# A change to a kernel

A Trainium2 kernel in raw Bass. Each change is traced through the code before it is run; then its result is given, and at the end why.

## The inputs

From the reference program:

~~~python
kernel_name = 'mk_conv_preact_d4_conv_nchw512_r2_067964'
~~~

The reference program's inputs, by name, type and shape:

~~~text
x: float32 [256, 256, 7, 7]
L0_conv_labels: int32 [256]
L0_conv_weight: float32 [42871, 256, 1, 1]
L0_conv_bias: float32 [42871]
L1_conv_w_qkv: float32 [768, 256, 1, 1]
L1_conv_w_dw: float32 [768, 1, 5, 5]
L1_conv_w_pw: float32 [768, 16, 1, 1]
L1_conv_w_proj: float32 [256, 512, 1, 1]
L1_conv_bn_gamma: float32 [256]
L1_conv_bn_beta: float32 [256]
L1_conv_bn_mean: float32 [256]
L1_conv_bn_var: float32 [256]
L2_conv_weight: float32 [1, 32, 1, 1]
L2_conv_bias: float32 [1, 32, 1, 1]
L2_conv_one: float32 [1, 32, 1]
L2_conv_zero: float32 [1, 32, 1]
L2_conv_theta: float32 [1, 2, 1, 1]
L2_conv_scale: float32 [1]
L3_conv_Wq: float32 [32, 256]
L3_conv_Wk: float32 [32, 256]
L3_conv_Wv: float32 [256, 256]
L3_conv_gamma: float32 [1]
~~~

## The kernel

This version passes the check below. Parts that the changes do not touch are left out, as marked.

~~~python
C = 256
HW = 7
S = HW * HW
NB = 16
YB = HW * NB
COLS = S * NB
HALF = COLS // 2
KT = C // 128
GS = 8
D = 16
MT = 6
TAPS = 5
PR = 2 * S
# ... lines 14 to 23 left out
def setup_phase(nc, bass, mybir, ins, W, n_classes):
# ... lines 25 to 27 left out
    AX = mybir.AxisListType
    ctx = ExitStack()
    with ctx:
        def sb(name, shape, dt=f32):
            return ctx.enter_context(nc.sbuf_tensor(name, shape, dt))
# ... lines 33 to 75 left out
        loads = [
# ... lines 77 to 79 left out
            (W["ident"][:, :], ins["c_ident"]), (W["image_of"][:, :], ins["c_image_of"]),
# ... lines 81 to 85 left out
            (W["gamma"][:, :], ins["gamma"].partition_broadcast(128)),
        ]
        conv_split = 32
        def conv_product(eng, g):
            v4 = dwx[:, :, :].rearrange("p (g y) x -> p g (y x)", g=48)
            eng.tensor_tensor(
                W["conv"][:, g:g + 8, :].rearrange("p g (k o) -> p g k o", o=D),
                v4[:, g:g + 8, :].unsqueeze(3).to_broadcast([XC, 8, TAPS * HW, D]),
                pw[:, g:g + 8, :].unsqueeze(2).to_broadcast([XC, 8, TAPS * HW, D]), ALU.mult).then_inc(conv_ok, 1)
        block = ctx.enter_context(nc.Block())
        @block.sync
        def _(sp):
            sp.dma_start(lab_row_i[:, :], ins["labels"].partition_broadcast(128)).then_inc(labels_in, 16)
            sp.dma_start(lab_col_i[:, :], ins["labels_by_row"]).then_inc(labels_in, 16)
            for dst, src in conv_loads:
                sp.dma_start(dst, src).then_inc(conv_loaded, 16)
            for dst, src in loads:
                sp.dma_start(dst, src).then_inc(loaded, 16)
            sp.wait_ge(loaded, 16 * len(loads))
        @block.vector
        def _(v):
# ... lines 107 to 115 left out
            for d in range(TAPS):
                for xo in range(HW):
                    flag = taps[:, d * HW + xo:d * HW + xo + 1]
                    if d == 0:
                        v.tensor_scalar(dwx[:, :, xo], dw[:, :, d], flag, None, ALU.mult).then_inc(tapped, 1)
                    else:
                        v.wait_ge(tapped, HW * (d - 1) + xo + 1)
                        v.scalar_tensor_tensor(dwx[:, :, xo], dw[:, :, d], flag, dwx[:, :, xo],
                                               ALU.mult, ALU.add).then_inc(tapped, 1)
# ... lines 125 to 129 left out
            link(v.tensor_tensor(same[:, :, :], same[:, :, :], earlier[:, :, :], ALU.mult))
            link(v.tensor_reduce(dups[:, :], same[:, :, :], AX.X, ALU.add))
# ... lines 132 to 134 left out
            for t in range(KT):
                v.tensor_scalar(place[:, t, :], iota[:, :], rank[:, t:t + 1], first[:, t:t + 1],
                                ALU.is_equal, ALU.mult).then_inc(place_ok, 1)
            v.wait_ge(found, 1)
            link(v.tensor_copy(uniq[:, :], p_uniq[:, :]))
            link(v.tensor_scalar(negative[:, :], uniq[:, :], 0.0, float(n_classes), ALU.is_lt, ALU.mult))
            link(v.tensor_tensor(wrapped[:, :], uniq[:, :], negative[:, :], ALU.add))
# ... lines 142 to 144 left out
            link(v.tensor_tensor(W["bn_scale"][:, :], bn_std[:, :], bn[:, 0, :], ALU.mult))
            link(v.tensor_tensor(bn_t[:, :], bn[:, 2, :], W["bn_scale"][:, :], ALU.mult))
# ... lines 147 to 152 left out
        def _(pe):
# ... lines 154 to 166 left out
            for u in range(KT):
                for t in range(KT):
                    mm = pe.transpose(p_w[:, t, 128 * u:128 * u + 128],
                                      rows[:, u, 128 * t:128 * t + 128], W["ident"][:, :])
            mm.then_inc(turned, 1)
        @block.gpsimd
        def _(pool):
            pool.wait_ge(loaded, 16 * len(loads))
            pool.tensor_scalar(bn_t[:, :], bn[:, 3, :], 1e-5, None, ALU.add).then_inc(bn_eps, 1)
# ... lines 176 to 188 left out
def layer_one_phase(nc, bass, mybir, ins, W, x2_out, fwd, back, chunks):
# ... lines 190 to 193 left out
    AX = mybir.AxisListType
    ctx = ExitStack()
    with ctx:
        def sb(name, shape):
            return ctx.enter_context(nc.sbuf_tensor(name, shape, f32))
# ... lines 199 to 202 left out
        xa = sb("xa", [128, KT, COLS])
        xb = sb("xb", [128, KT, COLS])
        z = sb("z", [128, KT, COLS])
        sq = sb("sq", [128, KT, COLS])
        qkv = sb("qkv", [128, MT, COLS])
        qr = sb("qr", [128, 2, COLS])
        cx = sb("cx", [XC, 2, 8, YB])
        cy = sb("cy", [XC, 2, 8, YB])
        kT = sb("kT", [PR, 2, 2, 128])
        vT = sb("vT", [PR, 2, 2, 2, HC, VC])
# ... lines 213 to 216 left out
        o = sb("o", [128, COLS])
        stat = sb("stat", [128, KT * NB])
# ... lines 219 to 227 left out
        x_in, xa_free = sem("x_in"), sem("xa_free")
# ... lines 229 to 241 left out
        stored, ones_ok = sem("stored"), sem("ones_ok")
        met_g, met_sp = sem("met_g"), sem("met_sp")
        def by_image(ap):
            return ap.rearrange("p t (s b) -> p t b s", b=NB)
# ... lines 246 to 249 left out
        def wait(eng, s, count):
            if not isinstance(count, int) or count > 0:
                eng.wait_ge(s, count)
# ... lines 253 to 256 left out
        PE_AHEAD = {3.25: [("stat", 0)], 5: [("stat", 1)], 7: [("layer0", 0)], 7.5: [("layer0", 1)],
                    8: [("layer0", 2)], 8.5: [("layer0", 3)], 9.5: [("stat", 2)], 11.25: [("stat", 3)]}
        V_AHEAD = {2: [("sum", 0)], 3.5: [("centre", 0)], 4: [("square_sum", 0)], 5: [("var", 0)],
                   6.5: [("scale", 0)], 7: [("layer0", 0)], 7.5: [("layer0", 1)], 8: [("layer0", 2)],
                   9: [("layer0", 3), ("sum", 1)], 10: [("centre", 1)], 10.5: [("square_sum", 1)],
# ... lines 262 to 266 left out
        def pe_stat(pe, it, k):
            pe.wait_ge(summed, 4 * it + k + 1)
            wait_g(pe, it, k)
            pe.matmul(p_g[:, 0:KT * NB], W["mask8"][:, :], stat[:, :], start=True, stop=True).then_inc(g_mm, 1)
# ... lines 271 to 279 left out
        def pe_layer0(pe, it, n):
# ... lines 281 to 286 left out
            for t in range(KT):
                mm = pe.matmul(p_g[:, 0:HALF], W["w_sub"][:, t, 128 * m:128 * m + 128],
                               z[:, t, HALF * h:HALF * h + HALF], start=(t == 0), stop=(t == KT - 1))
            mm.then_inc(l0_mm, 1)
        def pe_qkv(pe, it, n):
# ... lines 292 to 299 left out
            for t in range(KT):
                mm = pe.matmul(p_stream[h][:, 0:HALF], W["w_qkv"][:, t, 128 * m:128 * m + 128],
                               z[:, t, HALF * h:HALF * h + HALF], start=(t == 0), stop=(t == KT - 1))
# ... lines 303 to 325 left out
        def pe_turn(pe, it, u):
# ... lines 327 to 334 left out
            for pr in range(2):
                for i, tile in enumerate((kt, vt)):
                    rows = pair_of(qkv[:, tile, :], 2 * w + pr)
                    mm = pe.transpose(p_t[0:PR, pr, 128 * i:128 * i + 128], rows, W["ident"][:, :])
# ... lines 339 to 364 left out
        def pe_out_turn(pe, it, u):
            pe.wait_ge(on_ok, UN * it + u + 1)
            wait(pe, o_ev, UN * it + u)
            for pr in range(2):
                mm = pe.transpose(p_ot[:, pr, 0:128], oN[:, u % 2, pr, :], W["ident"][:, :])
# ... lines 370 to 372 left out
        def pe_proj(pe, it, q, n, ahead):
# ... lines 374 to 384 left out
            pe.matmul(p_stream[proj_bank(q, n)][:, 0:HALF], W["w_proj"][:, q, 128 * m:128 * m + 128],
                      o[:, HALF * h:HALF * h + HALF], start=True, stop=True).then_inc(proj_mm, 1)
        def pe_ahead(pe, it, what, n):
            if what == "stat":
# ... lines 389 to 425 left out
        def v_norm(v, it, k, what):
            n = 2 * it + k
            src = xa
            if what == "sum":
                if k == 0:
                    v.wait_ge(x_in, 16 * KT * (it + 1))
# ... lines 432 to 435 left out
                v.tensor_reduce(stat[:, :], by_image(src[:, :, :]), AX.X, ALU.add).then_inc(summed, 1)
            elif what == "centre":
                v.wait_ge(g_mm, 2 * n + 1)
                v.tensor_scalar(mean[:, :, :].rearrange("p t b -> p (t b)"), p_g[:, 0:KT * NB],
                                1.0 / (GS * S), None, ALU.mult).then_inc(mean_ok, 1)
# ... lines 441 to 447 left out
            elif what == "square_sum":
                v.wait_ge(squared, n + 1)
                v.tensor_reduce(stat[:, :], by_image(sq[:, :, :]), AX.X, ALU.add).then_inc(summed, 1)
            elif what == "var":
                v.wait_ge(g_mm, 2 * n + 2)
                v.tensor_scalar(var[:, :], p_g[:, 0:KT * NB], 1.0 / (GS * S), 1e-5,
                                ALU.mult, ALU.add).then_inc(var_ok, 1)
            else:
                v.wait_ge(rstd_ok, n + 1)
                v.tensor_tensor(by_position(z[:, :, :]), by_position(z[:, :, :]),
                                over_positions(rstd[:, :, :]), ALU.mult).then_inc(z_ok, 1)
        def v_layer0(v, it, n):
            m, h = n // 2, n % 2
            v.wait_ge(l0_mm, 4 * it + n + 1)
            cols = xa[:, m, HALF * h:HALF * h + HALF]
            v.scalar_tensor_tensor(cols, p_g[:, 0:HALF], W["b_sub"][:, m:m + 1], cols,
                                   ALU.add, ALU.add).then_inc(x1_ok, 1)
        def v_qkv(v, it, n):
# ... lines 466 to 470 left out
            v.tensor_copy(qkv[:, m, HALF * h:HALF * h + HALF], p_stream[h][:, 0:HALF]).then_inc(qkv_ev, 1)
        def v_vk(v, it, u):
            v.wait_ge(vk_mm, UN * it + u + 1)
            wait(v, out_mm, UN * it + u - 1)
            dst = vk[:, u % 2, :, :, :].rearrange("p r i n -> p (r i) n")
            src = p_vk[:, u % 2, 0:4 * VC].rearrange("p (k n) -> p k n", k=4)
            v.tensor_tensor(dst[:, :, 0:128].rearrange("p k (c n) -> p k c n", c=HC),
                            src[:, :, 0:2 * D].unsqueeze(2).to_broadcast([128, 4, HC, 2 * D]),
                            W["mask_vo"][:, 0:128].rearrange("p (c n) -> p c n", c=HC).unsqueeze(1).to_broadcast([128, 4, HC, 2 * D]),
                            ALU.mult).then_inc(vk_ev, 1)
            v.tensor_tensor(dst[:, :, 128:VO], src[:, :, 2 * D:VC].to_broadcast([128, 4, 8]),
                            W["mask_vo"][:, 128:VO].unsqueeze(1).to_broadcast([128, 4, 8]),
                            ALU.mult).then_inc(vk_ev, 1)
        def v_norm_out(v, it, u):
            v.wait_ge(out_mm, UN * it + u + 1)
            v.tensor_scalar(den[:, :, :], p_out[:, :, 128:VO], 1e-15, None, ALU.add).then_inc(den_ok, 1)
# ... lines 487 to 490 left out
            v.tensor_tensor(oN[:, u % 2, :, :].rearrange("p r (h d) -> p r h d", h=8),
                            p_out[:, :, 0:128].rearrange("p r (h d) -> p r h d", h=8),
                            rden[:, :, :].unsqueeze(3).to_broadcast([128, 2, 8, D]), ALU.mult).then_inc(on_ok, 1)
        def v_proj(v, it, q):
            for n in range(4):
# ... lines 496 to 501 left out
                cols = xb[:, m, HALF * h:HALF * h + HALF]
                v.scalar_tensor_tensor(cols, p_stream[proj_bank(q, n)][:, 0:HALF], W["bn_scale"][:, m:m + 1], cols,
                                       ALU.mult, ALU.add).then_inc(proj_ev, 1)
# ... lines 505 to 534 left out
        def a_turn(a, it, u):
            a.wait_ge(t_mm, UN * it + u + 1)
            wait(a, vk_mm, UN * it + u - 1)
            a.activation(kT[:, u % 2, :, :], p_t[0:PR, :, 0:128], ACT.Relu).then_inc(k_ev, 1)
            for i in range(2):
                a.activation(vT[:, u % 2, :, i, :, 0:2 * D],
                             p_t[0:PR, :, 128:256].rearrange("r q (c n) -> r q c n", c=HC), ACT.Copy,
                             scale=W["image_of"][:, i:i + 1]).then_inc(v_ev, 1)
        def a_out(a, it, u):
# ... lines 544 to 547 left out
            a.activation(o[:, :].rearrange("p (i b s) -> p b i s", i=2, b=8)[:, 2 * w:2 * w + 2, :, :],
                         p_ot[:, :, 0:128].rearrange("p r (i s) -> p r i s", i=2)[:, :, :, 0:S],
                         ACT.Copy).then_inc(o_ev, 1)
        def a_conv(a, it, n):
# ... lines 552 to 555 left out
            a.activation(cy[:, k % 2, 4 * f:4 * f + 4, :].rearrange("p j n -> p (j n)"),
                         p_stream[f][0:XC, 0:4 * YB],
                         ACT.Relu if ORDER[k] % 3 < 2 else ACT.Copy).then_inc(conv_ev, 1)
# ... lines 559 to 604 left out
        def sp_chunk(sp, it, ahead):
            if ahead is not None:
                for m in range(KT):
                    sp.wait_ge(xb_ok, KT * it + m + 1)
                    settle(sp, met_sp)
                    sp.dma_start(xa[:, m, :], ins["x"][ahead][:, m, :]).then_inc(x_in, 16)
# ... lines 611 to 619 left out
            sp.dma_start(x2_out[it], xb[:, :, :]).then_inc(stored, 16)
        def g_start(g, it):
# ... lines 622 to 627 left out
            wait(g, stored, 16 * it)
            g.wait_ge(centred, 2 * it + 2)
            settle(g, met_g)
            for m in range(KT):
                g.tensor_scalar(xb[:, m, :].rearrange("p (i b s) -> p s i b", i=2, b=8),
                                xa[:, m, :].rearrange("p (s i b) -> p s i b", i=2, b=8),
                                W["bn_shift"][:, m:m + 1], None, ALU.add).then_inc(xb_ok, 1)
# ... lines 635 to 646 left out
        def _(sp):
            for m in range(KT):
                sp.dma_start(xa[:, m, :], ins["x"][0][:, m, :]).then_inc(x_in, 16)
# ... lines 650 to 654 left out
            sp.wait_ge(stored, 16 * chunks)
# ... lines 656 to 668 left out
        def _(v):
            for n in range(2):
                for pr in range(2):
                    v.tensor_copy(vT[:, n, pr, :, :, 2 * D:VC].rearrange("p i c o -> p i (c o)"),
                                  W["image_of"][:, :].unsqueeze(2).to_broadcast([PR, 2, HC])).then_inc(ones_ok, 1)
            v.memset(p_out[:, :, :], 1.0).then_inc(ones_ok, 1)
            v.memset(p_ot[:, :, :], 0.0).then_inc(ones_ok, 1)
            v.wait_ge(ones_ok, 6)
            for step in V_AHEAD.values():
                for what in step:
                    v_ahead(v, 0, *what)
            for n in range(2 * MT):
                v_qkv(v, 0, n)
            v_chunk(v, 0, 1)
            for it in range(1, chunks - 1):
                v_chunk(v, it, it + 1)
            v_chunk(v, chunks - 1, None)
        @block.scalar
        def _(a):
            for k in range(2):
                a_square(a, 0, k)
            a_chunk(a, 0, 1)
            for it in range(1, chunks - 1):
                a_chunk(a, it, it + 1)
            a_chunk(a, chunks - 1, None)
        @block.gpsimd
        def _(g):
            for k in range(2):
                g_root(g, 0, k)
            g_chunk(g, 0, 1)
            for it in range(1, chunks - 1):
                g_chunk(g, it, it + 1)
            g_chunk(g, chunks - 1, None)
def gate_and_attention_phase(nc, bass, mybir, W, x2, out, ins, chunks):
    from contextlib import ExitStack
    f32 = mybir.dt.float32
    ALU = mybir.AluOpType
    ACT = mybir.ActivationFunctionType
    AX = mybir.AxisListType
    ctx = ExitStack()
    G = C // GS
    GR = 2 * G
    BH = NB // 2
    with ctx:
        def sb(name, shape):
            return ctx.enter_context(nc.sbuf_tensor(name, shape, f32))
        def ps(name, shape):
# ... lines 716 to 724 stand in the diff
        sq = [sb("sq2", [128, KT, COLS]), sb("sq3", [128, KT, COLS])]
        stat = [sb("stat2", [128, KT * NB]), sb("stat3", [128, KT * NB])]
        mean = [sb("mean2", [128, KT, NB]), sb("mean3", [128, KT, NB])]
        var = [sb("var2", [128, KT * NB]), sb("var3", [128, KT * NB])]
        rstd = [sb("rstd2", [128, KT, NB]), sb("rstd3", [128, KT, NB])]
        prod = sb("prod", [128, KT, COLS])
        gapped = sb("gapped", [128, KT, COLS])
        sel = sb("sel", [128, KT, G])
        spread = sb("spread", [GR, KT, 128])
        hot_exact = ctx.enter_context(nc.sbuf_tensor("hot_exact", [GR, HALF], mybir.dt.bfloat16))
        spread_exact = ctx.enter_context(nc.sbuf_tensor("spread_exact", [GR, KT, 128], mybir.dt.bfloat16))
        countdown = sb("countdown", [GR, HALF])
        ruler = sb("ruler", [GR, HW * BH])
        s_sb = sb("s_sb", [GR, HALF])
        hot = sb("hot", [GR, HALF])
        best = sb("best", [GR, BH])
        last = sb("last", [GR, BH])
        idx = sb("idx", [GR, BH])
        row = sb("row", [GR, BH])
        col = sb("col", [GR, BH])
        dist = sb("dist", [GR, 2, HW * BH])
        dist2 = sb("dist2", [GR, 2, HW * BH])
        gauss = sb("gauss", [GR, 2, HW * BH])
        dsum = sb("dsum", [GR, HALF])
        gap_sim = sb("gap_sim", [GR, HALF])
        sim = sb("sim", [GR, HALF])
        simsq = sb("simsq", [GR, HALF])
        gate = sb("gate", [GR, HALF])
        ssum = sb("ssum", [GR, BH])
        smean = sb("smean", [GR, BH])
        ssq = sb("ssq", [GR, BH])
        svar = sb("svar", [GR, BH])
        sstd = sb("sstd", [GR, BH])
        sinv = sb("sinv", [GR, BH])
        qv = sb("qv", [128, KT, NB])
        gapc = sb("gapc", [128, KT * NB])
        gapm = sb("gapm", [128, KT, NB])
        half_par = sb("half_par", [GR, 2])
        half_zero = sb("half_zero", [GR, 1])
        inv_scale = sb("inv_scale", [GR, 1])
        log_norm = sb("log_norm", [GR, 1])
        f_sb = sb("f_sb", [G + 2, COLS])
        g_sb = sb("g_sb", [G + 2, COLS])
        hh = sb("hh", [PR, 8, C])
        sc = sb("sc", [PR, 2, 4, PR])
        smx = sb("smx", [PR, 2, 4])
        neg_max = sb("neg_max", [PR, 2, 4])
        ssm = sb("ssm", [PR, 2, 4])
        srec = sb("srec", [PR, 2, 4])
        beta = sb("beta", [PR, 2, 4, PR])
        p_wide = ps("p_wide", [128, 2, 512])
        p_group = ps("p_group", [128, 2, 512])
        p_a = ps("p_a", [128, 2, 512])
        p_b = ps("p_b", [128, 2, 512])
        p_rows = [p_wide, p_group]
        names = """x_in xg_in stored consts met_sp met_g params logged
            sum2 g_mm2 mean2 centred2 squared2 var2 rstd2 z2 sum3 g_mm3 mean3 centred3 squared3 var3 rstd3 z3
# ... lines 782 to 788 stand in the diff
        def wait(eng, name, count):
            if not isinstance(count, int) or count > 0:
                eng.wait_ge(sems[name], count)
        def by_image(ap):
            return ap.rearrange("p t (b s) -> p t b s", b=NB)
        def over_positions(ap):
            return ap.unsqueeze(3).to_broadcast([128, KT, NB, S])
        def g_image(ap):
            return ap.rearrange("g (b s) -> g b s", b=BH)
        def g_over(ap):
            return ap.unsqueeze(2).to_broadcast([GR, BH, S])
        def by_half(ap):
            return ap.rearrange("p (i n) -> p i n", i=2)
        def rows_by_half(t):
            return p_rows[t][:, :, 0:HALF]
        def two_images(ap, n):
            return ap[:, PR * n:PR * n + PR]
        loads = [(sel[:, :, :], ins["c_sel"]), (spread[:, :, :], ins["c_spread"]),
                 (countdown[:, :], ins["c_countdown"]), (ruler[:, :], ins["c_ruler"]),
                 (g_sb[G:G + 2, :], ins["c_pair_g"]), (f_sb[G:G + 2, :], ins["c_pair_f"])]
        def v_sum(v, it, k):
            if k == 0:
                v.wait_ge(sems["x_in"], 16 * (it + 1))
# ... lines 812 to 818 stand in the diff
            done(v.tensor_scalar(mean[k][:, :, :].rearrange("p t b -> p (t b)"), p_wide[:, k, 0:KT * NB],
                                 1.0 / (GS * S), None, ALU.mult), f"mean{k + 2}")
# ... lines 821 to 827 stand in the diff
                done(v.scalar_tensor_tensor(gapc[:, :], stat[0][:, :], 1.0 / S,
                                            mean[0][:, :, :].rearrange("p t b -> p (t b)"),
                                            ALU.mult, ALU.subtract), "gapc")
        def v_square_sum(v, it, k):
            wait(v, f"squared{k + 2}", it + 1)
            if k == 0:
                wait(v, "gapc", it + 1)
            done(v.tensor_reduce(stat[k][:, :], by_image(sq[k][:, :, :]), AX.X, ALU.add), f"sum{k + 2}")
        def v_var(v, it, k):
            wait(v, f"g_mm{k + 2}", 2 * it + 2)
            done(v.tensor_scalar(var[k][:, :], p_wide[:, k, 0:KT * NB], 1.0 / (GS * S), 1e-5,
                                 ALU.mult, ALU.add), f"var{k + 2}")
        def v_scale(v, it, k):
            wait(v, f"rstd{k + 2}", it + 1)
            if k == 0:
# ... lines 843 to 849 stand in the diff
            done(ins_, name)
            wait(v, name, it + 1)
        def v_gap(v, it):
            wait(v, "rstd2", it + 1)
            wait(v, "gapc", it + 1)
            wait(v, "gapped", it)
            done(v.tensor_tensor(gapm[:, :, :].rearrange("p t b -> p (t b)"), gapc[:, :],
                                 rstd[0][:, :, :].rearrange("p t b -> p (t b)"), ALU.mult), "gapm")
        def v_hot(v, it):
            wait(v, "s_ev", it + 1)
            v_then(v, it, v.tensor_reduce(best[:, :], g_image(s_sb[:, :]), AX.X, ALU.max), "best")
            wait(v, "hot_mm", 2 * it)
            v_then(v, it, v.tensor_tensor(g_image(hot[:, :]), g_image(s_sb[:, :]), g_over(best[:, :]),
                                          ALU.is_equal), "at_best")
            v_then(v, it, v.tensor_tensor(hot[:, :], hot[:, :], countdown[:, :], ALU.mult), "counted")
            v_then(v, it, v.tensor_reduce(last[:, :], g_image(hot[:, :]), AX.X, ALU.max), "last")
            done(v.tensor_tensor(g_image(hot_exact[:, :]), g_image(hot[:, :]), g_over(last[:, :]),
                                 ALU.is_equal), "hot")
        def v_dist(v, it):
            v_then(v, it, v.tensor_scalar(idx[:, :], last[:, :], -1.0, float(S), ALU.mult, ALU.add), "idx")
            for r in range(1, HW):
                if r == 1:
                    i = v.tensor_scalar(row[:, :], idx[:, :], float(HW * r), None, ALU.is_ge)
                else:
                    i = v.scalar_tensor_tensor(row[:, :], idx[:, :], float(HW * r), row[:, :], ALU.is_ge, ALU.add)
                done(i, "row")
                wait(v, "row", (HW - 1) * it + r)
            v_then(v, it, v.scalar_tensor_tensor(col[:, :], row[:, :], -float(HW), idx[:, :],
                                                 ALU.mult, ALU.add), "col")
            for k, at in enumerate((row, col)):
                done(v.tensor_tensor(dist[:, k, :].rearrange("g (b y) -> g b y", b=BH),
                                     ruler[:, :].rearrange("g (b y) -> g b y", b=BH),
                                     at[:, :].unsqueeze(2).to_broadcast([GR, BH, HW]), ALU.subtract), "apart")
            wait(v, "apart", 2 * it + 2)
            for k in range(2):
                done(v.tensor_scalar(dist[:, k, :], dist[:, k, :], W["theta"][:, k:k + 1], None, ALU.mult), "dist")
        def v_picked(v, it):
            for t in range(KT):
                wait(v, "hot_mm", 2 * it + t + 1)
                done(v.tensor_tensor(by_half(prod[:, t, :]), by_half(z[0][:, t, :]), rows_by_half(t),
                                     ALU.mult), "picked")
            wait(v, "picked", 2 * it + 2)
            v_then(v, it, v.tensor_reduce(qv[:, :, :], by_image(prod[:, :, :]), AX.X, ALU.add), "qv")
            done(v.tensor_tensor(by_image(prod[:, :, :]), by_image(z[0][:, :, :]),
                                 over_positions(qv[:, :, :]), ALU.mult), "prod")
        def v_dsum(v, it):
            wait(v, "gauss", it + 1)
            done(v.tensor_tensor(
                dsum[:, :].rearrange("g (b x y) -> g b x y", x=HW, y=HW),
                gauss[:, 0, :].rearrange("g (b y) -> g b y", b=BH).unsqueeze(2).to_broadcast([GR, BH, HW, HW]),
                gauss[:, 1, :].rearrange("g (b x) -> g b x", b=BH).unsqueeze(3).to_broadcast([GR, BH, HW, HW]),
                ALU.add), "dsum")
        def v_sim(v, it):
            wait(v, "dsum", it + 1)
            wait(v, "sim_mm", it + 1)
            v_then(v, it, v.scalar_tensor_tensor(sim[:, :], p_group[0:GR, 0, 0:HALF], half_zero[:, 0:1],
                                                 dsum[:, :], ALU.mult, ALU.mult), "sim_max")
            wait(v, "gap_ev", it + 1)
            v_then(v, it, v.tensor_tensor(sim[:, :], sim[:, :], gap_sim[:, :], ALU.add), "sim")
            v_then(v, it, v.tensor_reduce(ssum[:, :], g_image(sim[:, :]), AX.X, ALU.add), "ssum")
            v_then(v, it, v.tensor_scalar(smean[:, :], ssum[:, :], 1.0 / S, None, ALU.mult), "smean")
            done(v.tensor_tensor(g_image(sim[:, :]), g_image(sim[:, :]), g_over(smean[:, :]),
                                 ALU.subtract), "sim_centred")
        def v_spread_of_sim(v, it):
            wait(v, "sim_squared", it + 1)
            v_then(v, it, v.tensor_reduce(ssq[:, :], g_image(simsq[:, :]), AX.X, ALU.add), "ssq")
            done(v.tensor_scalar(svar[:, :], ssq[:, :], 1.0 / (S - 1), None, ALU.mult), "svar")
        def v_context(v, it):
            wait(v, "sstd", it + 1)
            v_then(v, it, v.tensor_scalar(sstd[:, :], sstd[:, :], 1e-5, None, ALU.add), "sstd_eps")
            v_then(v, it, v.reciprocal(sinv[:, :], sstd[:, :]), "sinv")
            done(v.tensor_tensor(g_image(sim[:, :]), g_image(sim[:, :]), g_over(sinv[:, :]),
                                 ALU.mult), "context")
        def v_x3(v, it):
            for t in range(KT):
                wait(v, "gate_mm", 2 * it + t + 1)
                if t == 0:
                    wait(v, "sim_mm", it + 1)
                done(v.scalar_tensor_tensor(by_half(prod[:, t, :]), rows_by_half(t), 1.0,
                                            by_half(z[0][:, t, :]), ALU.add, ALU.mult), "gated")
# ... lines 930 to 937 stand in the diff
            return ap.unsqueeze(3).to_broadcast([PR, 2, 4, PR])
        def v_max(v, it):
            wait(v, "score_mm", 2 * it + 2)
            v_then(v, it, v.tensor_reduce(smx[:, :, :], scores, AX.X, ALU.max), "smx")
            wait(v, "exp", 8 * it)
            done(v.tensor_scalar(neg_max[:, :, :], smx[:, :, :], -1.0, None, ALU.mult), "neg_max")
        def v_probs(v, it):
# ... lines 945 to 957 stand in the diff
                    step(v, chunk, *more)
            run(v_sum, norm3, 1)
            run(v_hot, gate)
            run(v_mean, norm3, 1)
            run(v_mean, norm2, 0)
            run(v_centre, norm3, 1)
            run(v_picked, gate)
            run(v_centre, norm2, 0)
            run(v_square_sum, norm3, 1)
            run(v_dist, gate)
            run(v_var, norm3, 1)
            run(v_max, attend)
            run(v_dsum, gate)
            run(v_sim, gate)
            run(v_spread_of_sim, gate)
            run(v_square_sum, norm2, 0)
            run(v_context, gate)
            run(v_var, norm2, 0)
            run(v_probs, attend)
            run(v_sum, intake, 0)
            run(v_x3, gate)
            run(v_scale, norm2, 0)
            run(v_gap, norm2)
            run(v_scale, norm3, 1)
            run(v_x4, attend, 0)
            run(v_x4, attend, 1)
        def pe_stat(pe, it, k, n):
            wait(pe, f"sum{k + 2}", 2 * it + n + 1)
            if n == 1:
                wait(pe, f"mean{k + 2}", it + 1)
            else:
                wait(pe, f"var{k + 2}", it)
            done(pe.matmul(p_wide[:, k, 0:KT * NB], W["mask8"][:, :], stat[k][:, :], start=True, stop=True),
                 f"g_mm{k + 2}")
        def pe_rows_read(pe, it, name, count):
            wait(pe, name, KT * count * it + count)
        def pe_sums_read(pe, it, k, name):
            wait(pe, f"{name}{k + 2}", it + 1)
        def pe_group_sum(pe, src, name):
            for t in range(KT):
                for i in range(2):
                    mm = pe.matmul(p_group[G * i:G * i + G, 0, 0:HALF], sel[:, t, :], by_half(src[:, t, :])[:, i],
                                   start=(t == 0), stop=(t == KT - 1))
            done(mm, name)
        def pe_spread(pe, sel_rows, src, t, name):
            for i in range(2):
                mm = pe.matmul(p_rows[t][:, i, 0:HALF], sel_rows[G * i:G * i + G, t, :],
# ... lines 1005 to 1018 left out
                    wait(pe, "gap_ev", it + 1)
                pe_spread(pe, spread_exact, hot_exact, t, "hot_mm")
        def pe_sim(pe, it):
            wait(pe, "prod", it + 1)
            pe_group_sum(pe, prod, "sim_mm")
        def pe_gate(pe, it):
            wait(pe, "tanh", it + 1)
            for t in range(KT):
                if t == 1:
                    wait(pe, "sim_max", it + 1)
                pe_spread(pe, spread, gate, t, "gate_mm")
        def pe_fg(pe, it):
            wait(pe, "z3", it + 1)
            wait(pe, "x4_ok", 2 * it - 1)
            for t in range(KT):
                for h in range(2):
                    mm = pe.matmul(p_a[2 * G * h:2 * G * h + 2 * G, 0, 0:HALF], W["wqk"][:, t, :],
                                   z[1][:, t, HALF * h:HALF * h + HALF], start=(t == 0), stop=(t == KT - 1))
            done(mm, "fg_mm")
        def pe_scores(pe, it):
            wait(pe, "fg_ev", 4 * it + 4)
            for h in range(2):
                for q in range(4):
                    f, g = (two_images(t[:, :], 4 * h + q) for t in (f_sb, g_sb))
                    mm = pe.matmul(p_a[0:PR, h, PR * q:PR * q + PR], g, f, start=True, stop=True)
                done(mm, "score_mm")
        def pe_hh(pe, it, n):
            wait(pe, "z3", it + 1)
            if n < 2:
                wait(pe, "x4_ok", 2 * it)
            else:
                wait(pe, "hh_ev", 4 * it + n - 1)
            for q in range(2):
                for t in range(KT):
                    mm = pe.matmul(p_b[0:PR, n % 2, C * q:C * q + C], two_images(z[1][:, t, :], 2 * n + q),
                                   W["wv"][:, t, :], start=(t == 0), stop=(t == KT - 1))
                done(mm, "hh_mm")
        def pe_turn(pe, it):
            wait(pe, "probs", it + 1)
            for h in range(2):
                wait(pe, "hh_ev", 4 * it + 3 + h)
                for q in range(4):
                    mm = pe.transpose(p_b[0:PR, h, PR * q:PR * q + PR], sc[:, h, q, :], W["ident"][0:PR, 0:PR])
                done(mm, "bt_mm")
# ... lines 1063 to 1072 stand in the diff
                if chunk is not None:
                    step(pe, chunk, *more)
            run(pe_fg, attend)
            run(pe_gap, gate)
            run(pe_stat, norm3, 1, 0)
            run(pe_stat, norm2, 0, 0)
            run(pe_sums_read, norm3, 1, "mean")
            run(pe_sums_read, norm2, 0, "mean")
            run(pe_hot, gate)
            run(pe_scores, attend)
            run(pe_hh, attend, 0)
            run(pe_sim, gate)
            run(pe_rows_read, gate, "picked", 1)
            run(pe_stat, norm3, 1, 1)
            run(pe_hh, attend, 1)
            run(pe_hh, attend, 2)
            run(pe_stat, norm2, 0, 1)
            run(pe_sums_read, norm3, 1, "var")
            run(pe_sums_read, norm2, 0, "var")
            run(pe_gate, gate)
            run(pe_hh, attend, 3)
            run(pe_turn, attend)
            run(pe_out, attend, 0)
            run(pe_sums, norm2)
            run(pe_out, attend, 1)
            run(pe_rows_read, gate, "gated", 1)
# ... lines 1099 to 1108 stand in the diff
        def a_gap(a, it):
            wait(a, "gap_mm", it + 1)
            done(a.activation(gap_sim[:, :], p_group[0:GR, 0, 0:HALF], ACT.Copy,
                              scale=W["g_par"][:, 2:3]), "gap_ev")
        def a_gauss(a, it):
            wait(a, "dist", 2 * it + 2)
            done(a.activation(dist2[:, :, :], dist[:, :, :], ACT.Square, scale=inv_scale[:, 0:1]), "dist2")
            wait(a, "dist2", it + 1)
            done(a.activation(gauss[:, :, :], dist2[:, :, :], ACT.Exp, scale=-0.5, bias=log_norm[:, 0:1]), "gauss")
        def a_sim_square(a, it):
            wait(a, "sim_centred", it + 1)
            done(a.activation(simsq[:, :], sim[:, :], ACT.Square), "sim_squared")
        def a_tanh(a, it):
            wait(a, "context", it + 1)
            wait(a, "gate_mm", 2 * it)
            done(a.activation(gate[:, :], sim[:, :], ACT.Tanh, scale=half_par[:, 0:1], bias=half_par[:, 1:2]), "tanh")
        def a_fg(a, it):
            wait(a, "fg_mm", it + 1)
            wait(a, "score_mm", 2 * it)
            for h in range(2):
                for k, dst in enumerate((f_sb, g_sb)):
                    done(a.activation(dst[0:G, HALF * h:HALF * h + HALF], p_a[2 * G * h + G * k:2 * G * h + G * k + G, 0, 0:HALF],
                                      ACT.Copy), "fg_ev")
        def a_exp(a, it):
            wait(a, "neg_max", it + 1)
            wait(a, "bt_mm", 2 * it)
            for h in range(2):
                for q in range(4):
                    done(a.activation(sc[:, h, q, :], scores[:, h, q, :], ACT.Exp, bias=neg_max[:, h, q:q + 1]), "exp")
        def a_hh(a, it, n):
            wait(a, "hh_mm", 8 * it + 2 * n + 2)
            if n == 0:
                wait(a, "o_mm", 4 * it)
            done(a.activation(hh[:, 2 * n:2 * n + 2, :], p_b[0:PR, n % 2, :].rearrange("r (q c) -> r q c", q=2),
                              ACT.Copy), "hh_ev")
        def a_beta(a, it):
            for h in range(2):
                wait(a, "bt_mm", 2 * it + h + 1)
                done(a.activation(beta[:, h, :, :], p_b[0:PR, h, 0:4 * PR].rearrange("r (q n) -> r q n", q=4),
                                  ACT.Copy), "bt_ev")
        def a_body(a, intake, norm2, gate, norm3, attend):
            def run(step, chunk, *more):
                if chunk is not None:
# ... lines 1152 to 1158 stand in the diff
            run(a_gauss, gate)
            run(a_exp, attend)
            run(a_hh, attend, 1)
            run(a_hh, attend, 2)
            run(a_sim_square, gate)
            run(a_tanh, gate)
            run(a_hh, attend, 3)
            run(a_beta, attend)
            run(a_sums, norm2)
        def g_root(g, it, k):
            wait(g, f"var{k + 2}", it + 1)
            wait(g, f"z{k + 2}", it)
            if k == 0:
                wait(g, "gapm", it)
            settle(g, sems["met_g"])
            done(g.tensor_tensor(rstd[k][:, :, :].rearrange("p t b -> p (t b)"), var[k][:, :], W["minus_half"][:, :],
                                 ALU.pow), f"rstd{k + 2}")
        def g_gapped(g, it):
            wait(g, "gapm", it + 1)
# ... lines 1178 to 1188 stand in the diff
        def g_body(g, intake, norm2, gate, norm3, attend):
# ... lines 1190 to 1196 stand in the diff
            run(g_gapped, norm2)
# ... lines 1198 to 1204 stand in the diff
            sp.dma_start(x2_gate[:, :, :], x2[it]).then_inc(sems["xg_in"], 16)
        def sp_store(sp, it):
            wait(sp, "x4_ok", 2 * it + 2)
            settle(sp, sems["met_sp"])
            sp.dma_start(out[it], x4[:, :, :]).then_inc(sems["stored"], 16)
        def sp_body(sp, intake, norm2, gate, norm3, attend):
            def run(step, chunk):
                if chunk is not None:
                    step(sp, chunk)
            run(sp_load_gate, gate)
            run(sp_load, intake)
            run(sp_store, attend)
        def bodies(eng, body):
            def peeled(first, end):
                for r in range(first, end):
                    body(eng, *[r - k if 0 <= r - k < chunks else None for k in range(5)])
            peeled(0, chunks + 4)
        block = ctx.enter_context(nc.Block())
        @block.sync
        def _(sp):
            for dst, src in loads:
                sp.dma_start(dst, src).then_inc(sems["consts"], 16)
            bodies(sp, sp_body)
            sp.wait_ge(sems["stored"], 16 * chunks)
        @block.tensor
        def _(pe):
            pe.wait_ge(sems["consts"], 16 * len(loads))
            pe.wait_ge(sems["params"], 5)
            bodies(pe, pe_body)
        @block.vector
        def _(v):
            v.wait_ge(sems["consts"], 16 * len(loads))
            done(v.tensor_scalar(half_par[:, :], W["g_par"][:, 0:2], 0.5, None, ALU.mult), "params")
            done(v.tensor_scalar(half_zero[:, :], W["g_par"][:, 3:4], 0.5, None, ALU.mult), "params")
            done(v.reciprocal(inv_scale[:, :], W["theta"][:, 2:3]), "params")
            done(v.tensor_copy(spread_exact[:, :, :], spread[:, :, :]), "params")
            v.wait_ge(sems["logged"], 1)
            done(v.tensor_scalar(log_norm[:, :], log_norm[:, :], -1.0, -0.9189385332046727,
                                 ALU.mult, ALU.add), "params")
            v.wait_ge(sems["params"], 5)
            bodies(v, v_body)
        @block.scalar
        def _(a):
            done(a.activation(log_norm[:, :], W["theta"][:, 2:3], ACT.Ln), "logged")
            a.wait_ge(sems["params"], 5)
# ... lines 1250 to 1253 left out
def program(nc, ins, out, chunks, n_classes):
# ... lines 1255 to 1258 left out
    x2 = nc.dram_tensor("x2_scratch", (chunks, 128, KT, COLS), f32, kind="Internal").ap()
    fwd = nc.dram_tensor("qkv_scratch", (MT, 128, COLS), f32, kind="Internal").ap()
    back = nc.dram_tensor("agg_scratch", (MT, XC, 8, YB), f32, kind="Internal").ap()
    ctx = ExitStack()
    with ctx:
        W = {}
        for name, shape in (
            ("w_qkv", [128, KT, 3 * C]), ("w_proj", [128, 4, C]), ("wv", [128, KT, C]), ("wqk", [128, KT, 64]),
            ("w_sub", [128, KT, C]), ("b_sub", [128, KT]), ("mask8", [128, 128]), ("mask_vo", [128, VO]),
            ("ident", [128, 128]), ("image_of", [PR, 2]), ("bn_scale", [128, KT]), ("bn_shift", [128, KT]),
            ("g_par", [64, 4]), ("theta", [64, 3]), ("gamma", [128, 1]),
# ... lines 1270 to 1272 left out
        with nc.sbuf_tensor("conv", [XC, 48, TAPS * XC], f32) as conv:
            W["conv"] = conv
            setup_phase(nc, bass, mybir, ins, W, n_classes)
            layer_one_phase(nc, bass, mybir, ins, W, x2, fwd, back, chunks)
        gate_and_attention_phase(nc, bass, mybir, W, x2, out, ins, chunks)
def constants():
# ... lines 1279 to 1282 left out
    s = np.arange(PR) % 2
    i = np.arange(COLS) // S % 2
    xs, ys = np.divmod(np.arange(S), HW)
    g = np.arange(32)
    return {
# ... lines 1288 to 1296 left out
        "c_countdown": np.broadcast_to((S - (ys * HW + xs)).astype(f)[None, None, :], (64, NB // 2, S)).reshape(64, HALF).copy(),
# ... lines 1298 to 1301 left out
def kernel(x, L0_conv_labels, L0_conv_weight, L0_conv_bias, L1_conv_w_qkv, L1_conv_w_dw, L1_conv_w_pw,
# ... lines 1303 to 1326 left out
    arrays = {
        "x": contiguous(x.reshape(chunks, NB, KT, 128, HW, HW).transpose(0, 3, 2, 5, 4, 1).reshape(chunks, 128, KT, COLS)),
# ... lines 1329 to 1338 left out
        "gamma": np.asarray(L3_conv_gamma).reshape(1),
# ... lines 1340 to 1344 left out
    out = nc.dram_tensor("out", (chunks, 128, KT, COLS), mybir.dt.float32, kind="ExternalOutput").ap()
# ... lines 1346 to 1349 left out
~~~

## The check

Each version is built for the chip and then run in the instruction-level simulator with its race detector on. The run must end, and the outputs must be finite and agree with the reference within bounds. A version can fail by a data race, a semaphore race, a deadlock, NaN or inf, wrong values, a read of memory that it has not written, or a refusal by the build. The simulator fills memory that was never written with NaN and refuses most reads of bytes that still belong to an earlier tile. The race detector takes semaphore waits and drains, with what follows from them, as order. Queue order serves between TensorE's matmuls and transposes, except in the row-tile case below; on another engine it does not order a compute instruction's write after an earlier compute instruction's read, whatever the distance. It also counts as data races, when nothing orders them, two engines on one PSUM bank and 32-partition quadrant, reads included; two matmuls from different row tiles of one tiling mode into one bank and quadrant; and two Pool instructions in which different Q7 cores both read or both write the same 16 partitions, the cores being counted from each operand's start partition. A wait on an engine's compute instruction covers its earlier compute instructions. Most reads of SBUF or PSUM bytes last written under another tensor's name are refused, padding included.

## Change 1, to the kernel above

~~~diff
--- before.py
+++ after.py
@@ -716,9 +716,11 @@
             return ctx.enter_context(nc.psum_tensor(name, shape, f32))
         def sem(name):
             return ctx.enter_context(nc.semaphore(name))
-        x = [sb("x2", [128, KT, COLS]), sb("x3", [128, KT, COLS])]
+        x2_in = sb("x2", [128, KT, COLS])
         x2_gate = sb("x2_gate", [128, KT, COLS])
-        x3_attend = sb("x3_attend", [128, KT, COLS])
+        x3 = [sb("x3_0", [128, KT, COLS]), sb("x3_1", [128, KT, COLS])]
+        def normed(it, k):
+            return x2_in if k == 0 else x3[it % 2]
         x4 = sb("x4", [128, KT, COLS])
         zc = [sb("zc2", [128, KT, COLS]), sb("zc3", [128, KT, COLS])]
         z = [sb("z2", [128, KT, COLS]), sb("z3", [128, KT, COLS])]
@@ -782,7 +784,7 @@
             s_mm s_ev best at_best counted last hot gapc gapm gapped hot_mm idx row col apart dist dist2 gauss
             picked qv prod gap_mm gap_ev sim_mm dsum sim_max sim ssum smean sim_centred sim_squared ssq svar
             sstd sstd_eps sinv context tanh gate_mm gated x3
-            fg_mm fg_ev score_mm smx neg_max exp hh_mm hh_ev ssm srec probs bt_mm bt_ev o_mm x3_kept x3z x4_ok""".split()
+            fg_mm fg_ev score_mm smx neg_max exp hh_mm hh_ev ssm srec probs bt_mm bt_ev o_mm x4_ok""".split()
         sems = {name: sem("p2_" + name) for name in names}
         def done(ins_, name):
             return ins_.then_inc(sems[name], 1)
@@ -812,7 +814,7 @@
             else:
                 wait(v, "x3", it + 1)
             wait(v, f"g_mm{k + 2}", 2 * it)
-            done(v.tensor_reduce(stat[k][:, :], by_image(x[k][:, :, :]), AX.X, ALU.add), f"sum{k + 2}")
+            done(v.tensor_reduce(stat[k][:, :], by_image(normed(it, k)[:, :, :]), AX.X, ALU.add), f"sum{k + 2}")
         def v_mean(v, it, k):
             wait(v, f"g_mm{k + 2}", 2 * it + 1)
             wait(v, f"centred{k + 2}", it)
@@ -821,7 +823,7 @@
         def v_centre(v, it, k):
             wait(v, f"mean{k + 2}", it + 1)
             wait(v, f"z{k + 2}", it)
-            done(v.tensor_tensor(by_image(zc[k][:, :, :]), by_image(x[k][:, :, :]),
+            done(v.tensor_tensor(by_image(zc[k][:, :, :]), by_image(normed(it, k)[:, :, :]),
                                  over_positions(mean[k][:, :, :]), ALU.subtract), f"centred{k + 2}")
             if k == 0:
                 wait(v, "gapm", it)
@@ -843,7 +845,7 @@
                 wait(v, "gated", 2 * it)
             else:
                 wait(v, "hh_mm", 8 * it)
-                wait(v, "x3z", it)
+                wait(v, "o_mm", 4 * it)
             done(v.tensor_tensor(by_image(z[k][:, :, :]), by_image(zc[k][:, :, :]),
                                  over_positions(rstd[k][:, :, :]), ALU.mult), f"z{k + 2}")
         def v_then(v, it, ins_, name):
@@ -930,8 +932,8 @@
             wait(v, "gated", 2 * it + 2)
             v.wait_ge(sems["xg_in"], 16 * (it + 1))
             wait(v, "centred3", it)
-            wait(v, "x3_kept", it)
-            done(v.scalar_tensor_tensor(x[1][:, :, :], prod[:, :, :], 0.5, x2_gate[:, :, :],
+            wait(v, "x4_ok", 2 * it - 2)
+            done(v.scalar_tensor_tensor(x3[it % 2][:, :, :], prod[:, :, :], 0.5, x2_gate[:, :, :],
                                         ALU.mult, ALU.add), "x3")
         scores = p_a[0:PR, :, 0:4 * PR].rearrange("r h (q n) -> r h q n", q=4)
         def over(ap):
@@ -945,13 +947,14 @@
             wait(v, "exp", 8 * it + 8)
             v_then(v, it, v.tensor_reduce(ssm[:, :, :], sc[:, :, :, :], AX.X, ALU.add), "ssm")
             v_then(v, it, v.reciprocal(srec[:, :, :], ssm[:, :, :]), "srec")
-            done(v.tensor_tensor(sc[:, :, :, :], sc[:, :, :, :], over(srec[:, :, :]), ALU.mult), "probs")
+            done(v.scalar_tensor_tensor(sc[:, :, :, :], sc[:, :, :, :], W["gamma"][0:PR, 0:1], over(srec[:, :, :]),
+                                        ALU.mult, ALU.mult), "probs")
         def v_x4(v, it, m):
-            wait(v, "x3z", it + 1)
             wait(v, "o_mm", 4 * it + 2 * m + 2)
-            dst = by_half(x4[:, m, :])
-            done(v.scalar_tensor_tensor(dst, (p_a, p_b)[m][:, :, 0:HALF],
-                                        W["gamma"][:, 0:1], dst, ALU.mult, ALU.add), "x4_ok")
+            if m == 0:
+                wait(v, "stored", 16 * it)
+            done(v.tensor_tensor(by_half(x4[:, m, :]), (p_a, p_b)[m][:, :, 0:HALF], by_half(x3[it % 2][:, m, :]),
+                                 ALU.add), "x4_ok")
         def v_body(v, intake, norm2, gate, norm3, attend):
             def run(step, chunk, *more):
                 if chunk is not None:
@@ -1063,10 +1066,12 @@
         def pe_out(pe, it, m):
             for h in range(2):
                 wait(pe, "bt_ev", 2 * it + h + 1)
+                pe.matmul((p_a, p_b)[m][:, h, 0:HALF], W["ident"][:, :], z[1][:, m, HALF * h:HALF * h + HALF],
+                          start=True, stop=False)
                 for q in range(4):
                     mm = pe.matmul((p_a, p_b)[m][:, h, PR * q:PR * q + PR],
                                    hh[:, 4 * h + q, 128 * m:128 * m + 128], beta[:, h, q, :],
-                                   start=True, stop=True)
+                                   start=False, stop=(q == 3))
                 done(mm, "o_mm")
         def pe_body(pe, intake, norm2, gate, norm3, attend):
             def run(step, chunk, *more):
@@ -1099,10 +1104,6 @@
         def a_square(a, it, k):
             wait(a, f"centred{k + 2}", it + 1)
             done(a.activation(sq[k][:, :, :], zc[k][:, :, :], ACT.Square), f"squared{k + 2}")
-        def a_keep(a, it):
-            wait(a, "x3", it + 1)
-            wait(a, "x3z", it)
-            done(a.activation(x3_attend[:, :, :], x[1][:, :, :], ACT.Copy), "x3_kept")
         def a_sums(a, it):
             wait(a, "s_mm", it + 1)
             done(a.activation(s_sb[:, :], p_group[0:GR, 0, 0:HALF], ACT.Copy), "s_ev")
@@ -1152,7 +1153,6 @@
                     step(a, chunk, *more)
             run(a_fg, attend)
             run(a_gap, gate)
-            run(a_keep, norm3)
             run(a_square, norm3, 1)
             run(a_hh, attend, 0)
             run(a_square, norm2, 0)
@@ -1178,11 +1178,6 @@
             wait(g, "gap_mm", it)
             done(g.tensor_tensor(by_image(gapped[:, :, :]), by_image(z[0][:, :, :]),
                                  over_positions(gapm[:, :, :]), ALU.mult), "gapped")
-        def g_x3z(g, it):
-            wait(g, "z3", it + 1)
-            wait(g, "x3_kept", it + 1)
-            wait(g, "stored", 16 * it)
-            done(g.tensor_tensor(x4[:, :, :], x3_attend[:, :, :], z[1][:, :, :], ALU.add), "x3z")
         def g_deviation(g, it):
             wait(g, "svar", it + 1)
             done(g.tensor_tensor(sstd[:, :], svar[:, :], W["plus_half"][:, :], ALU.pow), "sstd")
@@ -1190,7 +1185,6 @@
             def run(step, chunk, *more):
                 if chunk is not None:
                     step(g, chunk, *more)
-            run(g_x3z, attend)
             run(g_root, norm3, 1)
             run(g_deviation, gate)
             run(g_root, norm2, 0)
@@ -1198,7 +1192,7 @@
         def sp_load(sp, it):
             wait(sp, "centred2", it)
             settle(sp, sems["met_sp"])
-            sp.dma_start(x[0][:, :, :], x2[it]).then_inc(sems["x_in"], 16)
+            sp.dma_start(x2_in[:, :, :], x2[it]).then_inc(sems["x_in"], 16)
         def sp_load_gate(sp, it):
             wait(sp, "x3", it)
             settle(sp, sems["met_sp"])
~~~

### Trace

**Step 1. The hunks in order.**
- 716: `x` and `x3_attend` become `x2_in`, `x3[0]`, `x3[1]`. `normed(it, k)` selects one of them.
- 782: semaphores `x3_kept` and `x3z` are dropped.
- 812, 821: `v_sum` and `v_centre` read `normed(it, k)`.
- 843: `v_scale` for k=1 waits `o_mm` at `4 * it` in place of `x3z`.
- 930: `v_x3` writes `x3[it % 2]` and waits `x4_ok` at `2 * it - 2` in place of `x3_kept`.
- 945: `v_probs` folds gamma into `sc`. `v_x4` adds PSUM and `x3[it % 2]`, and takes over the wait on `stored`.
- 1063: `pe_out` puts an identity matmul of `z[1]` ahead of four accumulating matmuls in each bank of `p_a` or `p_b`.
- 1099, 1152: `a_keep` and its call go.
- 1178, 1190: `g_x3z` and its call go.
- 1198: the load goes to `x2_in`.

**Step 2. Names and space.** Three [128, KT, COLS] buffers are replaced by three of the same shape, so there is no growth. Printed uses of `x[0]` and `x[1]` are all rewritten; `ins["x"]` is a different object. Each `x3` buffer is written by `v_x3` before `v_sum` of that chunk, which waits `x3` at `it + 1`.

**Step 3. The arithmetic of the new output.** Before: x4 = x3 + z + gamma * o. Now `sc` carries `W["gamma"][0:PR, 0:1]` times `srec`, so `beta` is scaled by gamma. The bank holds z + gamma * o, and `v_x4` adds x3. Gamma is broadcast to all 128 partitions by `ins["gamma"].partition_broadcast(128)`, so scaling on the row partitions before the transpose gives the same factor. Columns: HALF = 392 and 4 * PR = 392. Pair 4h+q sits at column 392h + 98q of `z[1]`, which is column 98q of bank h. The values agree.

**Step 4. PSUM accumulation.** Does `start=True` on the identity matmul leave the bits right? It writes 128 partitions and columns 0:392 of bank h, setting their bits. The four matmuls with `start=False` write 128 partitions at columns 98q to 98q+98, each inside that range, so each adds. The Trainium skill's PSUM page says that the clear covers only the bank with the output, and the other h lies in the other bank. No second group is open in that bank, because the loop over h finishes one before the next. A [128, 392] fp32 output is 1568 bytes, within one bank.

**Step 5. Readers of the banks and of `z[1]`.** Is `z[1]` overwritten under the new identity matmul? `v_scale` for chunk it waits `o_mm` at `4 * it`; each chunk gives 2 per m, thus 4, so all reads of chunk it-1 are finished. The write of `z[1]` precedes `pe_hh`, which waits `z3` at `it + 1` earlier on the tensor queue. The scores in `p_a` are read by `a_exp` before `probs`, and `bt_ev` follows from that. The transposes in `p_b` are read by `a_beta`; both halves are waited for in `pe_out` with m=0. `x4_ok` guards the next chunk through `pe_fg` and `pe_hh`.

**Step 6. Can the `o_mm` wait in `v_scale` be met?** In round r the bodies receive intake r, norm2 r-1, gate r-2, norm3 r-3, attend r-4, from `r - k ... for k in range(5)`. `v_scale` for norm3 needs 4(r-3), which is `pe_out` of attend chunk r-4 in the same round. Those need `bt_ev`, hence `probs`, and `run(v_probs, attend)` stands earlier. Between the two `pe_out` calls lies `run(pe_sums, norm2)`. Its body is among the lines not shown; its likely producers on VectorE, `v_x3` and `v_gap`, are both queued before `run(v_scale, norm3, 1)`. Nothing printed closes a cycle here.

**Step 7. Can the new wait in `v_x3` be met?** The lines are `wait(v, "x4_ok", 2 * it - 2)` and then the write to `x3[it % 2]`. `x4_ok` is incremented only by `v_x4`, once for each m, so 2 per chunk. Both run on the vector queue, and `v_body` issues `run(v_x3, gate)` before `run(v_x4, attend, 0)` and `run(v_x4, attend, 1)`.

- Round 2: gate chunk 0, count -2, no wait. `x3[0]` is written.
- Round 3: gate chunk 1, count 0; the helper `wait` skips it. `x3[1]` is written. Attend is None, so `x4_ok` = 0.
- Round 4: gate chunk 2, count 2. Attend is chunk 0, and its two `v_x4` calls stand later in this same body. `x4_ok` is still 0.

VectorE therefore sits at a wait for 2 whose only increments come from instructions behind it on its own queue. Is there another source? The diff shows no other `done(..., "x4_ok")`; PE and SP only wait on it. In general, chunk r-2 needs 2(r-3), which is the count after chunk r-4, always produced later in the same round. The wait asks for the right protection, since `x3[0]` of chunk 0 is unread by `v_x4` at that moment, but it stands ahead of its producer.

**Step 8. Does chunk 2 exist?** `chunks` is set in omitted lines. The name carries 512, and at NB = 16 images to a chunk that would suggest 32. The middle loops `range(1, chunks - 1)` also point to more than two chunks. With only two chunks the wait would never have a positive count.

**Step 9. Does anything fail before round 4?** The removed `x3_kept` wait guarded a copy that no longer exists. `v_sum` and `v_centre` of norm3 chunk 0 in round 3 read `x3[0]`, while `v_x3` writes `x3[1]`; they do not overlap. `wait(v, "stored", 16 * it)` covers `x4` before its rewrite. Operand legality: `v_x4` has one PSUM input and one SBUF input; `v_probs` has SBUF operands starting at partition 0. No race or refusal is seen earlier.

**Step 10. Weighing.** One fault stands out: in round 4 the vector queue waits for `x4_ok` at 2 before the `v_x4` calls that raise it. It holds on every schedule with at least three chunks. The other engines then run dry behind `x3`, `probs` and `o_mm`. The forecast is a hang.

Verdict before the run: it deadlocks (chance of passing: 3 in 100).

### Result

The version deadlocked.

~~~text
DeadlockException: Deadlock detected!
simulate(): machine quiescent with 7 timeline(s) still parked — deadlock:
  Core 0: DVE waits for an instruction of its own.
  Core 0: DVE is stuck at I-26058 (TensorScalarPtr, kernel.py:936): p2_x4_ok (Sem243) is 0 and must be >= 2. DVE I-26071 (TensorTensor, kernel.py:956) would add 1, but comes 7 instructions after this wait, on the same engine; 31 more instructions would add to it.
  Core 0: SP is stuck at I-23660 (EventSemaphore, just before kernel.py:1203): p2_x4_ok (Sem243) is 0 and must be >= 2. DVE I-26071 (TensorTensor, kernel.py:956) would add 1, but comes 7 instructions after I-26058, where DVE is stuck; 31 more instructions would add to it.
  Core 0: PE is stuck at I-23981 (EventSemaphore, just before kernel.py:1002): p2_z2 (Sem179) is 3 and must be >= 4. DVE I-26061 (TensorTensor, kernel.py:849) would add 1, but comes 2 instructions after I-26058, where DVE is stuck; 12 more instructions would add to it.
  Core 0: ACT is stuck at I-27868 (Activation, kernel.py:1109): p2_s_mm (Sem188) is 3 and must be >= 4. PE I-23985 (Matmult, kernel.py:1002) would add 1, but comes 4 instructions after I-23981, where PE is stuck; 12 more instructions would add to it.
  Core 0: PL is stuck at I-28565 (EventSemaphore, just before kernel.py:1179): p2_gapm (Sem196) is 3 and must be >= 4. DVE I-26065 (TensorTensor, kernel.py:858) would add 1, but comes 4 instructions after I-26058, where DVE is stuck; 12 more instructions would add to it.
~~~

## Trying a fix

Step 7 found it: DVE sits at I-26058 with `p2_x4_ok` 0, needing 2, while I-26071 in `v_x4` stands later on its queue. A repair must queue the `x3` write behind `v_x4`, but leave `gated` ahead of `v_scale`, so `v_x3` is split.

~~~diff
--- before.py
+++ after.py
@@ -923,5 +923,5 @@
             done(v.tensor_tensor(g_image(sim[:, :]), g_image(sim[:, :]), g_over(sinv[:, :]),
                                  ALU.mult), "context")
-        def v_x3(v, it):
+        def v_gated(v, it):
             for t in range(KT):
                 wait(v, "gate_mm", 2 * it + t + 1)
@@ -930,4 +930,5 @@
                 done(v.scalar_tensor_tensor(by_half(prod[:, t, :]), rows_by_half(t), 1.0,
                                             by_half(z[0][:, t, :]), ALU.add, ALU.mult), "gated")
+        def v_x3(v, it):
             wait(v, "gated", 2 * it + 2)
             v.wait_ge(sems["xg_in"], 16 * (it + 1))
@@ -979,5 +980,5 @@
             run(v_probs, attend)
             run(v_sum, intake, 0)
-            run(v_x3, gate)
+            run(v_gated, gate)
             run(v_scale, norm2, 0)
             run(v_gap, norm2)
@@ -985,4 +986,5 @@
             run(v_x4, attend, 0)
             run(v_x4, attend, 1)
+            run(v_x3, gate)
         def pe_stat(pe, it, k, n):
             wait(pe, f"sum{k + 2}", 2 * it + n + 1)
~~~

Both `v_x4` calls of chunk r-4 now precede the write of chunk r-2 into the same buffer, so its count can be met. `z2` still follows `gated`, and `prod` is untouched until the next round's `v_sum` has waited for `x3`. No space or count changes. The risk is an unseen wait in `pe_sums`, or a race in the new `pe_out` that the hang hid; both seem unlikely. Chance of passing: 88 in 100.

The patched version passed the check.

The run confirms that the split ends the hang and that the new `pe_out` brings no race or wrong value; the patched version was not run on a chip. The fault is cured. The `x3` write now stands behind `o_mm` of the attend chunk, so it no longer overlaps that work. "A repair must queue" is false: a third `x3` buffer, with the wait lowered to `2 * it - 4`, could also serve.

## Why change 1 failed

The rule that decides the case comes from the code and the message: an increment behind its own wait on one queue never arrives. In the kernel before the change, `a_keep` copied `x[1]` to `x3_attend`, and `x3_kept` let `v_x3` overwrite `x[1]` without waiting for the last reader of the copy. The Trainium skill's PSUM page calls VectorE's queue strict FIFO, so a chip would hang too (not run).

The trace in hindsight. Step 7 decided it, with the right cause, round and count. Step 8 is false at "that would suggest 32": the message counts 1 + 31 instructions raising `x4_ok`, two per chunk, so 16 chunks, and chunk 2 exists. Step 10 is false at "run dry behind `x3`, `probs` and `o_mm`": the parked engines wait on `p2_z2` (PE), `p2_s_mm` (ACT), `p2_gapm` (Pool) and `p2_x4_ok` (SP), and `v_probs` of chunk 0 is issued before the stuck `v_x3`. Step 6 guessed the producers for the unseen body of `pe_sums` as `v_x3` and `v_gap`; PE's parked wait, likely in it, is on `z2`, from `v_scale` for norm2, which also precedes `v_scale` for norm3. The pass of the patched version bears out steps 3 to 5 on the values and the banks.

To carry over. When a change makes a software-pipelined writer wait for the last reader on its own engine, work out for each round which chunk's increment the wait needs and whether that reader is issued before it. Here a writer two chunks ahead of its reader, with two buffers, has to stand after that reader in the body, while the part that others wait for stays in front.
